# A change to a kernel

A Trainium2 kernel in raw Bass. Each change is traced through the code before it is run; then its result is given, and at the end why.

## The inputs

From the reference program:

~~~python
kernel_name = 'mk_adaln_ffn_d2_seqx_r8_b57a33'
~~~

The reference program's inputs, by name, type and shape:

~~~text
x: float32 [128, 32, 512]
cond_128: float32 [128, 128]
fside_S_0: float32 [32]
L0_cond_weight: float32 [32, 8, 9]
L0_cond_c_weight: float32 [32, 128]
L0_ffn_W_gate: float32 [512, 8]
L0_ffn_b_gate: float32 [8]
L0_ffn_W_e: float32 [8, 512, 512]
L0_ffn_b_e: float32 [8, 512]
L1_cond_W0: float32 [128, 128]
L1_cond_b0: float32 [128]
L1_cond_W1: float32 [128, 128]
L1_cond_b1: float32 [128]
L1_cond_W2: float32 [128, 8]
L1_cond_b2: float32 [8]
L1_cond_weight: float32 [8, 32, 32, 1]
L1_cond_bias_k: float32 [8, 32]
L1_ffn_qweight: int32 [64, 512]
L1_ffn_scales: float32 [512, 1]
L1_ffn_zeros: float32 [512, 1]
L1_ffn_bias: float32 [512]
~~~

## The kernel

This version passes the check below. Parts that the changes do not touch are left out, as marked.

~~~python
from contextlib import ExitStack
import numpy as np
import concourse.bass as bass
from concourse import mybir
F32 = mybir.dt.float32
BF16 = mybir.dt.bfloat16
F32R = mybir.dt.float32r
I32 = mybir.dt.int32
U32 = mybir.dt.uint32
ALU = mybir.AluOpType
ACT = mybir.ActivationFunctionType
AX = mybir.AxisListType
P = 128
N, C, L = 128, 32, 512
SUB = P // C
NG = N // SUB
TAPS, PAD, CG = 9, 4, 8
PH = L // P
B = 32
MH = P // B
SHIFTS = 3
KW = TAPS + 2 * (PH - 1)
E = 8
REGION = N * C + P
NT = (2 * N * C - E) // P + E
U = 4
XR = 4
RK = 2 * B
def live(i, n):
    return not isinstance(i, int) or 0 <= i < n
def wait(eng, sem, value):
    if not isinstance(value, int) or value > 0:
        eng.wait_ge(sem, value)
def stepped(eng, step, first, lo, hi, last):
    assert (hi - lo) % U == 0 and lo % U == 0
    for i in range(first, lo):
        step(i, i % U)
    with eng.Fori(0, (hi - lo) // U) as k:
        base = k * U + lo
        for j in range(U):
            step(base + j, j)
    for i in range(hi, last):
        step(i, i % U)
def ring_count(i, j, ring):
    return (i - j % ring) * (16 // ring) + 16
def build_program(nc, x, cond, fside, conv_w, ctx_w, w_gate, b_gate, w_e, b_e,
                  w0, b0, w1, b1, w2, b2, mix_w, mix_b, qweight, scales, zeros, bias, out):
    ctx = ExitStack()
    with ctx:
        def sb(name, shape, dt=F32):
            return ctx.enter_context(nc.sbuf_tensor(name, shape, dt))
        def sem(name):
            return ctx.enter_context(nc.semaphore(name))
        def dram(name, shape):
            return nc.dram_tensor(name, shape, F32, kind="Internal").ap()
        lists_d = dram("lists_d", (E * REGION, L))
# ... lines 57 to 78 left out
        ident = sb("ident", [P, P])
        before = sb("before", [P, P], BF16)
# ... lines 81 to 86 left out
        region = sb("region", [P, E])
        lane = sb("lane", [P, 1])
        base = sb("base", [P, E])
# ... lines 90 to 102 left out
        prefix = sb("prefix", [P, 4, 2 * E])
        tstart = sb("tstart", [P, E])
        offs = sb("offs", [P, E])
        doffs = sb("doffs", [P, E])
        mask = sb("mask", [P, E])
        mprod = sb("mprod", [P, E])
        tsum = sb("tsum", [P, 4])
        used = sb("used", [P, 1])
        tab_f = sb("tab_f", [P, 2])
        tab = sb("tab", [2, P], I32)
        tail_i = sb("tail_i", [1, E], I32)
        shift_e = sb("shift_e", [P, NG * 2])
        shift_s = sb("shift_s", [P, NG * 2])
        place_i = sb("place_i", [P, NG, 2], I32)
        gidx = sb("gidx", [P, U, 2], I32)
        cond_sb = sb("cond_sb", [N, P])
        condT = sb("condT", [P, N])
        cw_sb = sb("cw_sb", [C, P])
        cwT = sb("cwT", [P, C])
        fs_bc = sb("fs_bc", [P, C])
        ctx_sb = sb("ctx_sb", [N, C])
        w0_sb = sb("w0_sb", [P, P])
        w1_sb = sb("w1_sb", [P, P])
        w2_sb = sb("w2_sb", [P, E])
        b0_sb = sb("b0_sb", [P, 1])
        b1_sb = sb("b1_sb", [P, 1])
        b2_bc = sb("b2_bc", [P, E])
        mixb_w = sb("mixb_w", [E, C])
        g0 = sb("g0", [P, N])
        g1 = sb("g1", [P, N])
        att = sb("att", [N, E])
        att_m = sb("att_m", [N, 1])
        att_x = sb("att_x", [N, E])
        att_s = sb("att_s", [N, 1])
        att_r = sb("att_r", [N, 1])
        att_n = sb("att_n", [N, E])
        attT = sb("attT", [E, N])
        mixb_sb = sb("mixb_sb", [N, C])
        mixw_sb = ring_b[0:E, :, :].rearrange("k h n -> k (h n)")
# ... lines 142 to 159 left out
        terms_w = sb("terms_w", [RK, L], F32R)
        lane_i = sb("lane_i", [P, 1], I32)
        odd_i = sb("odd_i", [P, 1], I32)
        odd = sb("odd", [P, 1])
        even = sb("even", [P, 1])
        bank = [ctx.enter_context(nc.psum_tensor(f"bank{i}", [P, 512], F32)) for i in range(8)]
        ps_ph, ps_conv, ps_tok, ps_gate, ps_rank, ps_misc = (
            bank[1], bank[2:4], bank[4], bank[5], bank[6], bank[7])
        ps_exp = bank[2:4]
        ps_mix, ps_lin, ps_terms, ps_low = bank[4:6], bank[2:4], bank[6:8], bank[0:2]
        ident_ready = sem("ident_ready")
        pads_ready = sem("pads_ready")
        consts = sem("consts")
        mixbd_zero = sem("mixbd_zero")
        mixb_one = sem("mixb_one")
        wfull_zero = sem("wfull_zero")
        convw_in = sem("convw_in")
        cond_in = sem("cond_in")
        fs_in = sem("fs_in")
        gate_in = sem("gate_in")
        bg_in = sem("bg_in")
        mlp_in = sem("mlp_in")
# ... lines 182 to 210 left out
        rank_ready = sem("rank_ready")
        base_ready = sem("base_ready")
        row_ready = sem("row_ready")
        rowi_ready = sem("rowi_ready")
        scatter_go = sem("scatter_go")
        scattered = [sem(f"scattered{i}") for i in range(U)]
        table = sem("table")
        tab_done = sem("tab_done")
        tab_ready = sem("tab_ready")
        tail_out = sem("tail_out")
        place_ready = sem("place_ready")
        mlp_mm = sem("mlp_mm")
        mlp_ev = sem("mlp_ev")
        mix_out = sem("mix_out")
        mix_in = sem("mix_in")
        list_in = [sem(f"list_in{i}") for i in range(U)]
        lT_ready = sem("lT_ready")
        exp_done = sem("exp_done")
        sum_ready = sem("sum_ready")
# ... lines 230 to 251 left out
        N_CONSTS = 12
        N_NIBBLES = 7 + 4 * 2
        N_DEQ = N_NIBBLES + 3 + 3 + 3 + 9
        CTX_FIRST = 2 * P
        zeros_t = orow[:, 0, :]
        lo1, hi1 = U, NG - U
# ... lines 258 to 260 left out
        def _(sp):
# ... lines 262 to 270 left out
            sp.wait_ge(ctx_ready, 1)
            sp.dma_start(ctx_d, ctx_sb[:, :]).then_inc(ctx_out, 16)
            sp.wait_ge(ctx_out, 16)
            ctx_row = ctx_d.rearrange("(a n) c -> a (n c)", a=1)
            for i, cols in enumerate((slice(0, CTX_FIRST), slice(CTX_FIRST, N * C))):
                sp.dma_start(ctx_bc[:, cols], ctx_row[:, cols].to_broadcast((P, cols.stop - cols.start))).then_inc(ctx_in[i], 16)
            def load_we(e):
                return sp.dma_start(we[:, bass.ds(e, 1), :, :].rearrange("m a p n -> m (a p n)"),
                                    w_e[bass.ds(e, 1)].rearrange("a (m p) n -> m (a p n)", p=PH)).then_inc(we_in, 16)
            load_we(0)
            with sp.Fori(0, NG // XR - 1) as k:
                for j in range(XR):
                    sp.wait_ge(xT_ready, k * XR + j + 1)
                    sp.dma_start(xt[:, j, :], x_g[bass.ds(k * XR + XR + j, 1)].rearrange("a p l -> p (a l)")).then_inc(x_in[j], 16)
                load_we(k + 1)
            sp.wait_ge(table, 1)
            ends = [sp.alloc_register(f"end{e}") for e in range(E)]
            sp.load(ends, tail_i[0:1, :])
            for e in range(E):
                end = sp.snap(ends[e], min_val=e * REGION, max_val=(e + 1) * REGION - P)
                sp.dma_start(lists_d[bass.ds(end, P), :], zeros_t).then_inc(tail_out, 16)
            for s in scattered:
                sp.wait_ge(s, 32 * (NG // U))
            sp.wait_ge(tail_out, 16 * E)
            sp.wait_ge(tab_ready, 2)
            row_reg = sp.alloc_register("row_reg")
            def list_step(s, j):
                a = s + 3
                if live(a, NT):
                    ja = (j + 3) % U
                    sp.reg_load(row_reg, tab[0:1, bass.ds(a, 1)])
                    row = sp.snap(row_reg, min_val=0, max_val=E * REGION - P)
                    wait(sp, lT_ready, a - 3)
                    for mh in range(MH):
                        sp.dma_start(htok[mh * B:(mh + 1) * B, ja, :].rearrange("r (h n) -> r h n", h=MH),
                                     lists_d[bass.ds(row, P), mh * P:(mh + 1) * P].rearrange("(h r) n -> r h n", r=B)
                                     ).then_inc(list_in[ja], 16)
            stepped(sp, list_step, -3, lo2, hi2 - U, NT - 3)
            def row_step(g, j):
                a = g + 6
                if live(a, NG):
                    ja = (j + 6) % U
                    wait(sp, ya_ready, a - 3)
                    sp.dma_start(xt[:, ja, :], x_g[bass.ds(a, 1)].rearrange("a p l -> p (a l)")).then_inc(x3_in[ja], 16)
                if live(g, NG):
                    wait(sp, out_ready, g + 1)
                    sp.dma_start(out_g[bass.ds(g, 1)].rearrange("a p l -> p (a l)"), orow[:, j % 2, :]).then_inc(out_out[j % 2], 16)
            stepped(sp, row_step, -6, lo1, hi1 - U, NG)
            for s in out_out:
                sp.wait_ge(s, 16 * (NG // 2))
        @block.gpsimd
        def _(pool):
            pool.memset(ident[:, :], 0.0).then_inc(ident_ready, 1)
            pool.wait_ge(ident_ready, 1)
            pool.affine_select(out=ident[:, :], in_=ident[:, :], compare_op=ALU.not_equal, fill=1.0, base=0,
                               pattern=[[-1, P]], channel_multiplier=1).then_inc(ident_ready, 1)
            for edge in (0, P + 1):
                pool.memset(phases[:, :, :, edge:edge + 1], 0.0).then_inc(pads_ready, 1)
            pool.memset(wg[:, :, :], 0.0).then_inc(consts, 1)
            pool.memset(before[:, :], 1.0).then_inc(consts, 1)
            pool.wait_ge(consts, 2)
            pool.dma_start(wg[:, :, 0:E], w_gate.rearrange("(m p) e -> m p e", p=PH)).then_inc(gate_in, 16)
            pool.affine_select(out=before[:, :], in_=before[:, :], compare_op=ALU.is_ge, fill=0.0, base=-1,
                               pattern=[[1, P]], channel_multiplier=-1).then_inc(consts, 1)
            pool.memset(ones[:, :], 1.0).then_inc(consts, 1)
            exact = dict(allow_small_or_imprecise_dtypes=True)
            pool.iota(iota_e[:, :], pattern=[[1, E]], base=0, channel_multiplier=0, **exact).then_inc(consts, 1)
            pool.iota(region[:, :], pattern=[[REGION, E]], base=0, channel_multiplier=0, **exact).then_inc(consts, 1)
            pool.iota(base[:, :], pattern=[[REGION, E]], base=0, channel_multiplier=0, **exact).then_inc(consts, 1)
            pool.iota(lane[:, :], pattern=[[0, 1]], base=0, channel_multiplier=1, **exact).then_inc(consts, 1)
            pool.iota(lane_i[:, :], pattern=[[0, 1]], base=0, channel_multiplier=1).then_inc(consts, 1)
            pool.iota(cls[:, :], pattern=[[0, P // B], [1, B // 2], [0, 2]], base=0, channel_multiplier=0, **exact).then_inc(consts, 1)
            pool.memset(prefix[:, :, :], 0.0).then_inc(consts, 1)
            pool.memset(zeros_t, 0.0).then_inc(consts, 1)
            for dst, src in ((w0_sb[:, :], w0), (w1_sb[:, :], w1), (w2_sb[:, :], w2),
                             (b0_sb[:, :], b0.rearrange("(n a) -> n a", a=1)),
                             (b1_sb[:, :], b1.rearrange("(n a) -> n a", a=1)),
                             (b2_bc[:, :], b2.rearrange("(a e) -> a e", a=1).to_broadcast((P, E))),
                             (mixw_sb, mix_w.rearrange("k o i a -> k (o i a)")),
                             (mixb_w[:, :], mix_b)):
                pool.dma_start(dst, src).then_inc(mlp_in, 16)
            pool.memset(mix_bd[:, :, :], 0.0).then_inc(mixbd_zero, 1)
            def scatter_step(g, j):
                wait(pool, tok_ready, g + 1)
                wait(pool, rowi_ready, g + 1)
                pool.sem_inc(scatter_go, 1)
                for k in range(2):
                    pool.indirect_dma_start(lists_d, bass.IndirectOffsetOnAxis(ap=row_i[:, j, k:k + 1], axis=0),
                                            htok[:, j, :], None, bounds_check=E * REGION - 1,
                                            oob_is_err=False).then_inc(scattered[j], 16)
# ... lines 361 to 364 left out
            def gather(g, j):
                wait(pool, gidx_ready, g + 1)
                wait(pool, y_ready, g - 3)
                pool.sem_inc(gather_go, 1)
                for k in range(2):
                    pool.indirect_dma_start(found[:, j, k, :], None, result_d,
                                            bass.IndirectOffsetOnAxis(ap=gidx[:, j, k:k + 1], axis=0),
                                            bounds_check=NT * P - 1, oob_is_err=False).then_inc(gathered[j], 16)
            def step3(g, j):
                if live(g + 4, NG):
                    gather(g + 4, (j + 4) % U)
                a = g - 1
                if live(a, NG):
                    ja = (j - 1) % U
                    wait(pool, part_ready, a + 1)
                    wait(pool, out_out[ja % 2], (a - ja % 2) * 8)
                    pool.tensor_tensor(orow[:, ja % 2, :], part[:, ja, :], y_t[:, ja, :], ALU.add).then_inc(out_ready, 1)
            stepped(pool, step3, -4, lo1, hi1 - U, NG + 1)
        @block.scalar
        def _(act):
# ... lines 385 to 390 left out
            act.dma_start(zero_bc[:, :], zeros.rearrange("n a -> a n").to_broadcast((P, L))).then_inc(q_in, 16)
            act.dma_start(bias_bc[:, :], bias.rearrange("(a n) -> a n", a=1).to_broadcast((P, L))).then_inc(q_in, 16)
            act.dma_start(be_bc[:, :, :].rearrange("p e n -> p (e n)"),
                          b_e.rearrange("(a e) n -> a (e n)", a=1).to_broadcast((P, E * L))).then_inc(be_in, 16)
            def step1(g, j):
                a = g + 1
                if live(a, NG):
                    wait(act, ph_done, a + 1)
                    wait(act, conv_done, a - 1)
                    act.copy(phases[:, (j + 1) % 2, :, 1:P + 1].rearrange("k s (h l) -> k h s l", h=MH),
                             ps_ph[:, :].rearrange("k (h s l) -> k h s l", h=MH, s=SUB)).then_inc(ph_ready, 1)
                a = g - 1
                if live(a, NG):
                    ja = (j - 1) % U
                    wait(act, tok_done, a + 1)
                    wait(act, scattered[ja], (a - ja) * (32 // U))
                    act.copy(htok[:, ja, :].rearrange("t (h p l) -> t p h l", h=MH, p=PH),
                             ps_tok[:, :].rearrange("t (p h l) -> t p h l", p=PH, h=MH)).then_inc(tok_ready, 1)
            act.wait_ge(pads_ready, 2)
            stepped(act, step1, -1, lo1, hi1, NG + 1)
            act.wait_ge(mlp_in, 16 * 8)
            act.wait_ge(mlp_mm, 1)
            act.activation(g0[:, :], ps_misc[:, 0:N], ACT.Gelu, bias=b0_sb[:, 0:1]).then_inc(mlp_ev, 1)
            act.wait_ge(mlp_mm, 2)
            act.activation(g1[:, :], ps_misc[:, 0:N], ACT.Gelu, bias=b1_sb[:, 0:1]).then_inc(mlp_ev, 1)
            act.wait_ge(mlp_ev, 5)
            act.activation(att_x[:, :], att[:, :], ACT.Exp, accum_out=att_s[:, 0:1]).then_inc(mlp_ev, 1)
            act.wait_ge(mlp_ev, 11)
            act.dma_start(mixb_d, mixb_sb[:, :]).then_inc(mix_out, 16)
            act.dma_start(mix_d, mix_sb[:, :, :]).then_inc(mix_out, 16)
            def step2(s, j):
                a = s
                if live(a, NT):
                    wait(act, sum_ready, a + 1)
                    wait(act, result_out[j % 2], (a - j % 2) * 8)
                    act.activation(ring_b[:, j % 2, :], ring_a[:, j % 2, :], ACT.Relu, scale=0.5).then_inc(result_ready, 1)
                    wait(act, result_ready, a + 1)
                    act.dma_start(result_d[bass.ds(a * P, P), :], ring_b[:, j % 2, :]).then_inc(result_out[j % 2], 16)
            step2(0, 0)
            act.wait_ge(mixbd_zero, 1)
# ... lines 431 to 438 left out
            def step3(g, j):
# ... lines 440 to 444 left out
                if live(a, NG):
                    ja = (j + 1) % 2
                    wait(act, mixed_done, a + 1)
                    wait(act, lin_done, a - 1)
                    act.copy(high[:, ja, :], ps_mix[ja][:, :]).then_inc(high_ready, 1)
                a = g + 2
                if live(a, NG):
# ... lines 452 to 456 left out
                if live(a, NG):
                    ja = (j + 5) % U
                    wait(act, gathered[ja], (a - ja) * (32 // U))
                    act.copy(gidx[:, ja, :], place_i[:, bass.ds(a, 1), :].rearrange("p a k -> p (a k)")).then_inc(gidx_ready, 1)
            act.wait_ge(place_ready, 1)
            stepped(act, step3, -5, lo1, hi1 - U, NG)
        @block.vector
        def _(dve):
            dve.memset(wfull[:, :, :], 0.0).then_inc(wfull_zero, 1)
            dve.wait_ge(condT_done, 2)
            dve.tensor_copy(condT[:, :], ps_misc[:, 0:N]).then_inc(condT_ready, 1)
            dve.tensor_copy(cwT[:, :], ps_misc[:, N:N + C]).then_inc(condT_ready, 1)
            dve.wait_ge(ctx_mm, 1)
            dve.wait_ge(fs_in, 16)
            dve.tensor_tensor(ctx_sb[:, :], ps_misc[:, 0:C], fs_bc[:, :], ALU.add).then_inc(ctx_ready, 1)
            dve.wait_ge(convw_in, 16 * (C // CG))
            for s in range(SHIFTS):
# ... lines 474 to 477 left out
            dve.wait_ge(wT_done, 1)
            dve.tensor_copy(wconv[:, :, :, :].rearrange("k s p o -> k (s p o)"), bank[6][:, 0:SHIFTS * PH * C]).then_inc(wconv_ready, 1)
            deqs = [0]
            def deq_step(ins):
                deqs[0] += 1
                ins.then_inc(deq, 1)
                dve.wait_ge(deq, deqs[0])
            def pick_halves():
                half = orow[:, 1, :].bitcast(I32)
                odd_part = htok[:, 0, :]
                deq_step(dve.tensor_scalar(odd_i[:, :], lane_i[:, :], 1, None, ALU.bitwise_and))
                deq_step(dve.tensor_copy(odd[:, :], odd_i[:, :]))
                deq_step(dve.tensor_scalar(even[:, :], odd[:, :], -1.0, 1.0, ALU.mult, ALU.add))
                dve.wait_ge(q_in, 16 * 5)
                deq_step(dve.tensor_scalar(half, words[:, :], 16, None, ALU.logical_shift_right))
                deq_step(dve.tensor_scalar(odd_part, half, odd[:, 0:1], None, ALU.mult))
                deq_step(dve.tensor_scalar(half, words[:, :], 65535, None, ALU.bitwise_and))
                deq_step(dve.scalar_tensor_tensor(words[:, :], half, even[:, 0:1], odd_part, ALU.mult, ALU.add))
            def nibbles(j):
                nibble = orow[:, 1, :].bitcast(I32)
                deq_step(dve.tensor_scalar(nibble, words[:, :], 4 * j, 15, ALU.logical_shift_right, ALU.bitwise_and))
                deq_step(dve.tensor_copy(wq[:, j, :], nibble))
            def rank_masks():
                deq_step(dve.tensor_scalar(is_sum[:, :], cls[:, :], 0.0, None, ALU.is_equal))
                deq_step(dve.tensor_scalar(sel_b[:, :], cls[0:2, :], lane[0:2, 0:1], 1.0, ALU.subtract, ALU.is_equal))
                deq_step(dve.tensor_scalar(ones_r[:, :], cls[:, 0:RK], 0.0, 1.0, ALU.mult, ALU.add))
                deq_step(dve.tensor_scalar(cls_i[:, :], lane_i[:, :], B - 1, None, ALU.bitwise_and))
                deq_step(dve.tensor_scalar(cls_i[:, :], cls_i[:, :], 1, None, ALU.logical_shift_right))
                deq_step(dve.tensor_copy(cls_p[:, :], cls_i[:, :]))
                deq_step(dve.tensor_scalar(term[:, 0:1], cls_p[:, :], 0.0, -1.0, ALU.is_equal, ALU.mult))
                for k in range(1, 3):
                    deq_step(dve.tensor_scalar(term[:, k:k + 1], cls_p[:, :], float(k), None, ALU.is_equal))
# ... lines 510 to 512 left out
            def rank_sums():
                dve.wait_ge(colsum_done, 1)
                deq_step(dve.tensor_tensor(full, ps_low[0][0:RK, :], scale_bc[0:RK, :], ALU.mult))
                deq_step(dve.scalar_tensor_tensor(full, zero_bc[0:RK, :], float(-L), full, ALU.mult, ALU.add))
                deq_step(dve.tensor_scalar(full, full, term[0:RK, 1:2], None, ALU.mult))
            def rank_rows():
                deq_step(dve.scalar_tensor_tensor(full, zero_bc[0:RK, :], term[0:RK, 0:1], full, ALU.mult, ALU.add))
                deq_step(dve.scalar_tensor_tensor(full, bias_bc[0:RK, :], term[0:RK, 2:3], full, ALU.mult, ALU.add))
                deq_step(dve.tensor_copy(full_high.bitcast(F32R), full))
            def rank_split():
                deq_step(dve.tensor_tensor(full_low, full, full_high, ALU.subtract))
                deq_step(dve.tensor_scalar(full, full_high, even[0:RK, 0:1], None, ALU.mult))
                deq_step(dve.scalar_tensor_tensor(terms_w[:, :], full_low, odd[0:RK, 0:1], full, ALU.mult, ALU.add))
            def transpose_x(a, ja):
                wait(dve, x_in[ja], ring_count(a, ja, XR))
                wait(dve, ph_done, a - 1)
                dve.transpose(ring_a[:, ja % 2, :].rearrange("m (h q i) -> m q h i", h=MH, q=PH),
                              xt[:, ja, :].rearrange("c (h l q) -> c q h l", h=MH, q=PH)).then_inc(xT_ready, 1)
            transpose_x(0, 0)
            transpose_x(1, 1)
            dve.wait_ge(consts, N_CONSTS)
            pick_halves()
            dve.wait_ge(bg_in, 16)
            def step1(g, j):
                a, b = g - 1, g - 2
                ja, jb = (j - 1) % U, (j - 2) % U
                if isinstance(g, int) and g in (0, 2):
                    dve.wait_ge(ctx_in[g // 2], 16)
                if live(g, NG):
                    wait(dve, conv_done, g + 1)
                    wait(dve, tok_done, g - 1)
                    dve.tensor_tensor(hT[:, j % 2, :].rearrange("m (p s o) -> m s p o", p=PH, s=SUB),
                                      ps_conv[j % 2][:, :].rearrange("m (s p o) -> m s p o", s=SUB, p=PH),
                                      ctx_bc[:, bass.ds(g * P, P)].rearrange("m (s a o) -> m s a o", s=SUB, a=1).to_broadcast((P, SUB, PH, C)),
                                      ALU.add).then_inc(hT_ready, 1)
                if live(g + 2, NG):
                    transpose_x(g + 2, (j + 2) % U)
                if live(a, NG):
                    wait(dve, gate_done, a + 1)
                    dve.tensor_tensor(logit[:, :], ps_gate[:, 0:E], bg_bc[:, :], ALU.add).then_inc(logit_ready, 1)
                if live(b, NG):
                    wait(dve, rank_done, b + 1)
                    wait(dve, base_ready, b)
                    dve.tensor_tensor(rank[:, :], ps_rank[:, 0:E], base[:, :], ALU.add).then_inc(rank_ready, 1)
                if live(a, NG):
                    wait(dve, logit_ready, a + 1)
                if live(b, NG):
                    wait(dve, rank_ready, b + 1)
                    dve.tensor_tensor(base[:, :], base[:, :], ps_rank[:, E:2 * E], ALU.add).then_inc(base_ready, 1)
                if live(a, NG):
                    dve.max(top[:, :], logit[:, :]).then_inc(top_ready, 1)
                    wait(dve, top_ready, a + 1)
                if live(b, NG):
                    for k in range(2):
                        dve.scalar_tensor_tensor(picked[:, k, :], iota_e[:, :], expert_of[:, bass.ds(b, 1), k:k + 1].rearrange("p a k -> p (a k)"),
                                                 rank[:, :], ALU.is_equal, ALU.mult,
                                                 accum_out=row_of[:, bass.ds(b, 1), k:k + 1].rearrange("p a k -> p (a k)")).then_inc(row_ready, 1)
                if live(a, NG):
                    dve.max_index(topi[:, :], top[:, :], logit[:, :]).then_inc(topi_ready, 1)
                if live(b, NG):
                    wait(dve, row_ready, 2 * b + 2)
                    wait(dve, scattered[jb], (b - jb) * (32 // U))
                    dve.tensor_scalar(row_i[:, jb, :], row_of[:, bass.ds(b, 1), :].rearrange("p a k -> p (a k)"), 0.0, None, ALU.add).then_inc(rowi_ready, 1)
                if live(a, NG):
                    wait(dve, topi_ready, a + 1)
                    dve.tensor_scalar(expert_of[:, bass.ds(a, 1), :].rearrange("p a k -> p (a k)"), topi[:, 0:2], 0.0, None, ALU.add).then_inc(expert_ready, 1)
                    wait(dve, expert_ready, a + 1)
                    e1, e2 = (expert_of[:, bass.ds(a, 1), k:k + 1].rearrange("p a k -> p (a k)") for k in range(2))
                    dve.tensor_scalar(chosen1[:, :], iota_e[:, :], e1, None, ALU.is_equal).then_inc(chosen1_ready, 1)
                    wait(dve, chosen1_ready, a + 1)
                    wait(dve, rank_done, a - 3)
                    dve.scalar_tensor_tensor(chosen[:, ja, :], iota_e[:, :], e2, chosen1[:, :], ALU.is_equal, ALU.add).then_inc(chosen_ready, 1)
            stepped(dve, step1, 0, lo1, hi1, NG + 2)
            n = [0]
            def then(ins):
                n[0] += 1
                ins.then_inc(table, 1)
                dve.wait_ge(table, n[0])
            dve.wait_ge(base_ready, NG)
            then(dve.tensor_copy(tail_i[0:1, :], base[0:1, :]))
            then(dve.scalar_tensor_tensor(tcount[:, :], base[:, :], float(P - 1), region[:, :], ALU.add, ALU.subtract))
            then(dve.tensor_copy(tint[:, :], tcount[:, :]))
            then(dve.tensor_scalar(tshift[:, :], tint[:, :], 7, None, ALU.logical_shift_right))
            then(dve.tensor_copy(prefix[:, 0, E:], tshift[:, :]))
            for k in range(3):
                then(dve.tensor_tensor(prefix[:, k + 1, E:], prefix[:, k, E:], prefix[:, k, E - (1 << k):2 * E - (1 << k)], ALU.add))
            then(dve.tensor_tensor(tstart[:, :], prefix[:, 3, E:], prefix[:, 0, E:], ALU.subtract))
            then(dve.scalar_tensor_tensor(offs[:, :], tstart[:, :], float(-P), region[:, :], ALU.mult, ALU.add))
            then(dve.tensor_copy(doffs[:, 0:1], offs[:, 0:1]))
            then(dve.tensor_tensor(doffs[:, 1:E], offs[:, 1:E], offs[:, 0:E - 1], ALU.subtract))
            then(dve.tensor_scalar(used[:, :], prefix[:, 3, 2 * E - 1:2 * E], lane[:, 0:1], None, ALU.is_gt))
            then(dve.tensor_scalar(mask[:, :], tstart[:, :], lane[:, 0:1], None, ALU.is_le))
            then(dve.tensor_tensor(mprod[:, :], mask[:, :], doffs[:, :], ALU.mult))
            then(dve.tensor_reduce(tsum[:, 0:1], mprod[:, :], AX.X, ALU.add))
            then(dve.tensor_reduce(tsum[:, 1:2], mask[:, :], AX.X, ALU.add))
            then(dve.scalar_tensor_tensor(tsum[:, 2:3], lane[:, :], float(P), tsum[:, 0:1], ALU.mult, ALU.add))
            then(dve.tensor_scalar(tsum[:, 3:4], tsum[:, 1:2], -1.0, None, ALU.add))
            then(dve.tensor_scalar(tab_f[:, 0:2], tsum[:, 2:4], used[:, 0:1], None, ALU.mult))
            dve.sem_inc(tab_ready, 1)
            dve.wait_ge(tab_done, 1)
            dve.tensor_copy(tab[:, :], ps_misc[0:2, 256:256 + P]).then_inc(tab_ready, 1)
            dve.wait_ge(mlp_mm, 3)
            dve.tensor_tensor(att_n[:, :], ps_misc[:, 0:E], b2_bc[:, :], ALU.add).then_inc(mlp_ev, 1)
            dve.wait_ge(mlp_ev, 3)
            dve.tensor_reduce(att_m[:, :], att_n[:, :], AX.X, ALU.max).then_inc(mlp_ev, 1)
            dve.wait_ge(mlp_ev, 4)
            dve.tensor_scalar(att[:, :], att_n[:, :], att_m[:, 0:1], None, ALU.subtract).then_inc(mlp_ev, 1)
            dve.wait_ge(mlp_ev, 6)
            dve.reciprocal(att_r[:, :], att_s[:, :]).then_inc(mlp_ev, 1)
            dve.wait_ge(mlp_ev, 7)
            dve.tensor_scalar(att_n[:, :], att_x[:, :], att_r[:, 0:1], None, ALU.mult).then_inc(mlp_ev, 1)
            dve.wait_ge(mlp_mm, 4)
            dve.tensor_copy(attT[:, :], ps_misc[0:E, 0:N]).then_inc(mlp_ev, 1)
            for k in range(2):
                dve.wait_ge(mlp_mm, 5 + k)
                src = ps_mix[k][:, :].rearrange("n (o i) -> n i o", i=C)
                ins = dve.tensor_copy(mix_sb[:, :, k * 16:k * 16 + 16], src)
                if k == 0:
                    ins.then_inc(mlp_ev, 1)
                    dve.wait_ge(mlp_mm, 7)
                    dve.tensor_copy(mixb_sb[:, :], ps_misc[:, 0:C])
                else:
                    ins.then_inc(mlp_ev, 1)
            def find_places(first, last):
                rows2 = row_of[:, :, :].rearrange("p g k -> p (g k)")
                expert2 = expert_of[:, :, :].rearrange("p g k -> p (g k)")
                for e in range(first, last):
                    if e == 0:
                        then(dve.tensor_scalar(shift_s[:, :], expert2, 0.0, offs[:, 0:1], ALU.is_equal, ALU.mult))
                    else:
                        then(dve.tensor_scalar(shift_e[:, :], expert2, float(e), offs[:, e:e + 1], ALU.is_equal, ALU.mult))
                        then(dve.tensor_tensor(shift_s[:, :], shift_s[:, :], shift_e[:, :], ALU.add))
                if last == E:
                    dve.tensor_tensor(place_i[:, :, :].rearrange("p g k -> p (g k)"), rows2, shift_s[:, :], ALU.subtract).then_inc(place_ready, 1)
            dve.wait_ge(be_in, 16)
            dve.wait_ge(tail_out, 16 * E)
            def step2(s, j):
                a = s + 1
                if live(a, NT):
                    ja = (j + 1) % U
                    wait(dve, list_in[ja], (a - ja) * (64 // U) + 64)
                    wait(dve, exp_done, a - 1)
                    dve.transpose(hT[:, ja % 2, :].rearrange("m (p h r) -> m h p r", p=PH, h=MH),
                                  htok[:, ja, :].rearrange("r (h p l) -> r h p l", h=MH, p=PH)).then_inc(lT_ready, 1)
                if live(s, NT):
                    expert = dve.value_load(tab[1:2, bass.ds(s, 1)], min_val=0, max_val=E - 1)
                    wait(dve, exp_done, s + 1)
                    wait(dve, result_ready, s - 1)
                    dve.tensor_tensor(ring_a[:, j % 2, :], ps_exp[j % 2][:, :],
                                      be_bc[:, bass.ds(expert, 1), :].rearrange("p a n -> p (a n)"), ALU.add).then_inc(sum_ready, 1)
                if isinstance(s, int):
                    tasks = {0: rank_masks, 5: rank_sums, 6: rank_rows, 7: rank_split}
                    if s in tasks:
                        tasks[s]()
                    elif 1 <= s < 5:
                        nibbles(s - 1)
                    elif hi2 <= s < hi2 + 2:
                        find_places((s - hi2) * E // 2, (s - hi2 + 1) * E // 2)
# ... lines 671 to 673 left out
            def step3(g, j):
                a, b, c = g + 2, g + 1, g - 1
                ja, jb, jc = (j + 2) % U, (j + 1) % U, (j - 1) % U
                if live(c, NG):
                    wait(dve, lin_done, c + 1)
                    wait(dve, out_ready, c - 3)
                    dve.tensor_tensor(part[:, jc, :], ps_lin[jc % 2][:, :], scale_bc[:, :], ALU.mult).then_inc(scaled_ready, 1)
                if live(a, NG):
                    wait(dve, x3_in[ja], ring_count(a, ja, XR))
                    wait(dve, gathered[ja], (a - ja) * (32 // U) + 32)
                    wait(dve, out_ready, a - 3)
                    dve.tensor_tensor(y_t[:, ja, :], xt[:, ja, :], found[:, ja, 0, :], ALU.add).then_inc(ya_ready, 1)
                if live(c, NG):
                    wait(dve, scaled_ready, c + 1)
                    wait(dve, low_done, c + 1)
                    dve.tensor_tensor(part[:, jc, :], part[:, jc, :], ps_low[jc % 2][:, :], ALU.add).then_inc(part_ready, 1)
                if live(g, NG):
                    wait(dve, thigh_ready, g + 1)
                    lows = terms_t[B:RK, j % 2, :]
                    dve.tensor_tensor(lows, ps_terms[j % 2][B:RK, 0:P], lows.bitcast(F32), ALU.subtract).then_inc(tlow_ready, 1)
                if live(b, NG):
                    wait(dve, high_ready, b + 1)
                    wait(dve, lin_done, b - 1)
                    dve.tensor_tensor(low[:, jb % 2, :], ps_mix[jb % 2][:, :], high[:, jb % 2, :].bitcast(F32), ALU.subtract).then_inc(low_ready, 1)
                if live(a, NG):
                    wait(dve, ya_ready, a + 1)
                    wait(dve, ysum_ready, a - 1)
                    dve.scalar_tensor_tensor(y_t[:, ja, :], y_t[:, ja, :], 1.0, found[:, ja, 1, :], ALU.mult, ALU.add,
                                             accum_out=ysum[:, ja % 2:ja % 2 + 1]).then_inc(y_ready, 1)
            stepped(dve, step3, -2, lo1, hi1, NG + 1)
        @block.tensor
        def _(pe):
            pe.wait_ge(ident_ready, 2)
            pe.wait_ge(cond_in, 32)
            pe.transpose(ps_misc[:, 0:N], cond_sb[:, :], ident[:, :]).then_inc(condT_done, 1)
            pe.transpose(ps_misc[:, N:N + C], cw_sb[:, :], ident[0:C, 0:C]).then_inc(condT_done, 1)
            pe.wait_ge(condT_ready, 2)
            pe.matmul(ps_misc[:, 0:C], condT[:, :], cwT[:, :], start=True, stop=True).then_inc(ctx_mm, 1)
            pe.wait_ge(wsel_ready, 1)
            for s in range(SHIFTS):
                for p in range(PH):
                    at = (s * PH + p) * C
                    mm = pe.transpose(bank[6][:, at:at + C],
                                      wsel[:, s * PH + p, :, :].rearrange("o q i -> o (q i)"), ident[0:C, 0:C])
            mm.then_inc(wT_done, 1)
            def step1(g, j):
                if live(g, NG):
                    wait(pe, ph_ready, g + 1)
                    wait(pe, hT_ready, g - 1)
                    if isinstance(g, int) and g == 0:
                        pe.wait_ge(wconv_ready, 1)
                    for s in range(SUB):
                        for t in range(SHIFTS):
                            mm = pe.matmul(ps_conv[j % 2][:, s * P:(s + 1) * P], phases[:, j % 2, s, t:t + P],
                                           wconv[:, t, :, :].rearrange("k p o -> k (p o)"),
                                           start=(t == 0), stop=(t == SHIFTS - 1))
                    mm.then_inc(conv_done, 1)
                a = g + 1
                if live(a, NG):
                    wait(pe, xT_ready, a + 1)
                    wait(pe, ph_ready, a)
                    for h in range(MH):
                        mm = pe.transpose(ps_ph[:, h * P:(h + 1) * P], ring_a[:, (j + 1) % 2, h * P:(h + 1) * P], ident[:, :])
                    mm.then_inc(ph_done, 1)
                a = g - 1
                if live(a, NG):
                    ja = (j - 1) % U
                    wait(pe, hT_ready, a + 1)
                    wait(pe, logit_ready, a)
                    if isinstance(a, int) and a == 0:
                        pe.wait_ge(gate_in, 16)
                        pe.wait_ge(consts, N_CONSTS)
                    for p in range(PH):
                        mm = pe.matmul(ps_gate[:, 0:P], hT[:, ja % 2, p * P:(p + 1) * P], wg[:, p, :],
                                       start=(p == 0), stop=(p == PH - 1))
                    mm.then_inc(gate_done, 1)
                    wait(pe, tok_ready, a)
                    for p in range(PH):
                        mm = pe.transpose(ps_tok[:, p * P:(p + 1) * P], hT[:, ja % 2, p * P:(p + 1) * P], ident[:, :])
                    mm.then_inc(tok_done, 1)
                a = g - 2
                if live(a, NG):
                    ja = (j - 2) % U
                    wait(pe, chosen_ready, a + 1)
                    wait(pe, base_ready, a)
                    pe.matmul(ps_rank[:, 0:E], before[:, :], chosen[:, ja, :], start=True, stop=True)
                    pe.matmul(ps_rank[:, E:2 * E], ones[:, :], chosen[:, ja, :], start=True, stop=True).then_inc(rank_done, 1)
            stepped(pe, step1, -1, lo1, hi1, NG + 2)
            pe.wait_ge(mlp_in, 16 * 8)
            pe.matmul(ps_misc[:, 0:N], w0_sb[:, :], condT[:, :], start=True, stop=True).then_inc(mlp_mm, 1)
            pe.wait_ge(mlp_ev, 1)
            pe.matmul(ps_misc[:, 0:N], w1_sb[:, :], g0[:, :], start=True, stop=True).then_inc(mlp_mm, 1)
            pe.wait_ge(mlp_ev, 2)
            pe.wait_ge(tab_ready, 1)
            pe.transpose(ps_misc[0:2, 256:256 + P], tab_f[:, :], ident[:, :]).then_inc(tab_done, 1)
            pe.wait_ge(tab_ready, 2)
            pe.matmul(ps_misc[:, 0:E], g1[:, :], w2_sb[:, :], start=True, stop=True).then_inc(mlp_mm, 1)
            pe.wait_ge(mlp_ev, 8)
            pe.transpose(ps_misc[0:E, 0:N], att_n[:, :], ident[:, :]).then_inc(mlp_mm, 1)
            pe.wait_ge(mlp_ev, 9)
            for k in range(2):
                pe.matmul(ps_mix[k][:, :], attT[:, :], mixw_sb[:, k * 512:(k + 1) * 512], start=True, stop=True).then_inc(mlp_mm, 1)
            pe.matmul(ps_misc[:, 0:C], attT[:, :], mixb_w[:, :], start=True, stop=True).then_inc(mlp_mm, 1)
            pe.wait_ge(we_in, 16 * E)
            def step2(s, j):
                if live(s, NT):
                    expert = pe.value_load(tab[1:2, bass.ds(s, 1)], min_val=0, max_val=E - 1)
                    wait(pe, lT_ready, s + 1)
                    wait(pe, sum_ready, s - 1)
                    for p in range(PH):
                        mm = pe.matmul(ps_exp[j % 2][:, :], hT[:, j % 2, p * P:(p + 1) * P],
                                       we[:, bass.ds(expert, 1), p, :].rearrange("m a n -> m (a n)"),
                                       start=(p == 0), stop=(p == PH - 1))
                    mm.then_inc(exp_done, 1)
                if isinstance(s, int) and s == 5:
                    pe.wait_ge(deq, N_NIBBLES + 9)
                    for q in range(4):
                        mm = pe.matmul(ps_low[0][0:RK, :], ones_r[:, :], wq[:, q, :], start=(q == 0), stop=(q == 3))
                    mm.then_inc(colsum_done, 1)
# ... lines 793 to 795 left out
            def step3(g, j):
# ... lines 797 to 813 left out
                if live(a, NG):
# ... lines 815 to 817 left out
                    pe.matmul(terms, ysum_cols[:, ja % 2, :], mix_bd[:, bass.ds(a, 1), :].rearrange("c a t -> c (a t)"), start=True, stop=False)
                    pe.matmul(terms, sel_b[:, :], mixb_row[:, bass.ds(a * P, P)], start=False, stop=True).then_inc(terms_done, 1)
                if live(g, NG):
                    wait(pe, tlow_ready, g + 1)
                    wait(pe, part_ready, g - 1)
                    pe.matmul(ps_low[j % 2][:, :], terms_t[:, j % 2, :], terms_w[:, :], start=True, stop=True).then_inc(low_done, 1)
            stepped(pe, step3, -1, lo1, hi1, NG)
_INS = ['x', 'cond_128', 'fside_S_0', 'L0_cond_weight', 'L0_cond_c_weight', 'L0_ffn_W_gate', 'L0_ffn_b_gate',
# ... lines 826 to 828 left out
def kernel(**inputs):
# ... lines 830 to 833 left out
    for name in _INS:
        a = np.ascontiguousarray(inputs[name])
        arrays[f"in_{name}"] = a
        args.append(nc.dram_tensor(f"in_{name}", a.shape, mybir.dt.from_np(a.dtype), kind="ExternalInput").ap())
    result = nc.dram_tensor("out", (N, C, L), F32, kind="ExternalOutput").ap()
# ... lines 839 to 842 left out
~~~

## The check

Each version is built for the chip and then run in the instruction-level simulator with its race detector on. The run must end, and the outputs must be finite and agree with the reference within bounds. A version can fail by a data race, a semaphore race, a deadlock, NaN or inf, wrong values, a read of memory that it has not written, or a refusal by the build. The simulator fills memory that was never written with NaN and refuses most reads of bytes that still belong to an earlier tile.

## Change 1, to the kernel above

~~~diff
--- before.py
+++ after.py
@@ -21,7 +21,7 @@
 SHIFTS = 3
 KW = TAPS + 2 * (PH - 1)
 E = 8
-REGION = N * C + P
+REGION = P + N * C
 NT = (2 * N * C - E) // P + E
 U = 4
 XR = 4
@@ -110,7 +110,6 @@
         used = sb("used", [P, 1])
         tab_f = sb("tab_f", [P, 2])
         tab = sb("tab", [2, P], I32)
-        tail_i = sb("tail_i", [1, E], I32)
         shift_e = sb("shift_e", [P, NG * 2])
         shift_s = sb("shift_s", [P, NG * 2])
         place_i = sb("place_i", [P, NG, 2], I32)
@@ -166,6 +165,7 @@
         ps_ph, ps_conv, ps_tok, ps_gate, ps_rank, ps_misc = (
             bank[1], bank[2:4], bank[4], bank[5], bank[6], bank[7])
         ps_exp = bank[2:4]
+        ps_kernels = bank[0:2]
         ps_mix, ps_lin, ps_terms, ps_low = bank[4:6], bank[2:4], bank[6:8], bank[0:2]
         ident_ready = sem("ident_ready")
         pads_ready = sem("pads_ready")
@@ -217,7 +217,7 @@
         table = sem("table")
         tab_done = sem("tab_done")
         tab_ready = sem("tab_ready")
-        tail_out = sem("tail_out")
+        head_out = sem("head_out")
         place_ready = sem("place_ready")
         mlp_mm = sem("mlp_mm")
         mlp_ev = sem("mlp_ev")
@@ -277,21 +277,18 @@
             def load_we(e):
                 return sp.dma_start(we[:, bass.ds(e, 1), :, :].rearrange("m a p n -> m (a p n)"),
                                     w_e[bass.ds(e, 1)].rearrange("a (m p) n -> m (a p n)", p=PH)).then_inc(we_in, 16)
+            sp.wait_ge(consts, N_CONSTS)
+            for e in range(E):
+                sp.dma_start(lists_d[e * REGION:e * REGION + P, :], zeros_t).then_inc(head_out, 16)
             load_we(0)
             with sp.Fori(0, NG // XR - 1) as k:
                 for j in range(XR):
                     sp.wait_ge(xT_ready, k * XR + j + 1)
                     sp.dma_start(xt[:, j, :], x_g[bass.ds(k * XR + XR + j, 1)].rearrange("a p l -> p (a l)")).then_inc(x_in[j], 16)
                 load_we(k + 1)
-            sp.wait_ge(table, 1)
-            ends = [sp.alloc_register(f"end{e}") for e in range(E)]
-            sp.load(ends, tail_i[0:1, :])
-            for e in range(E):
-                end = sp.snap(ends[e], min_val=e * REGION, max_val=(e + 1) * REGION - P)
-                sp.dma_start(lists_d[bass.ds(end, P), :], zeros_t).then_inc(tail_out, 16)
+            sp.wait_ge(head_out, 16 * E)
             for s in scattered:
                 sp.wait_ge(s, 32 * (NG // U))
-            sp.wait_ge(tail_out, 16 * E)
             sp.wait_ge(tab_ready, 2)
             row_reg = sp.alloc_register("row_reg")
             def list_step(s, j):
@@ -335,8 +332,8 @@
             pool.memset(ones[:, :], 1.0).then_inc(consts, 1)
             exact = dict(allow_small_or_imprecise_dtypes=True)
             pool.iota(iota_e[:, :], pattern=[[1, E]], base=0, channel_multiplier=0, **exact).then_inc(consts, 1)
-            pool.iota(region[:, :], pattern=[[REGION, E]], base=0, channel_multiplier=0, **exact).then_inc(consts, 1)
-            pool.iota(base[:, :], pattern=[[REGION, E]], base=0, channel_multiplier=0, **exact).then_inc(consts, 1)
+            pool.iota(region[:, :], pattern=[[REGION, E]], base=P, channel_multiplier=0, **exact).then_inc(consts, 1)
+            pool.iota(base[:, :], pattern=[[REGION, E]], base=P, channel_multiplier=0, **exact).then_inc(consts, 1)
             pool.iota(lane[:, :], pattern=[[0, 1]], base=0, channel_multiplier=1, **exact).then_inc(consts, 1)
             pool.iota(lane_i[:, :], pattern=[[0, 1]], base=0, channel_multiplier=1).then_inc(consts, 1)
             pool.iota(cls[:, :], pattern=[[0, P // B], [1, B // 2], [0, 2]], base=0, channel_multiplier=0, **exact).then_inc(consts, 1)
@@ -406,15 +403,19 @@
                     wait(act, scattered[ja], (a - ja) * (32 // U))
                     act.copy(htok[:, ja, :].rearrange("t (h p l) -> t p h l", h=MH, p=PH),
                              ps_tok[:, :].rearrange("t (p h l) -> t p h l", p=PH, h=MH)).then_inc(tok_ready, 1)
+                if isinstance(g, int) and g >= hi1:
+                    if g == hi1:
+                        act.wait_ge(mlp_in, 16 * 8)
+                        act.wait_ge(mlp_mm, 1)
+                        act.activation(g0[:, :], ps_misc[:, 0:N], ACT.Gelu, bias=b0_sb[:, 0:1]).then_inc(mlp_ev, 1)
+                    if g == hi1 + 1:
+                        act.wait_ge(mlp_mm, 2)
+                        act.activation(g1[:, :], ps_misc[:, 0:N], ACT.Gelu, bias=b1_sb[:, 0:1]).then_inc(mlp_ev, 1)
+                    if g == hi1 + 3:
+                        act.wait_ge(mlp_ev, 5)
+                        act.activation(att_x[:, :], att[:, :], ACT.Exp, accum_out=att_s[:, 0:1]).then_inc(mlp_ev, 1)
             act.wait_ge(pads_ready, 2)
             stepped(act, step1, -1, lo1, hi1, NG + 1)
-            act.wait_ge(mlp_in, 16 * 8)
-            act.wait_ge(mlp_mm, 1)
-            act.activation(g0[:, :], ps_misc[:, 0:N], ACT.Gelu, bias=b0_sb[:, 0:1]).then_inc(mlp_ev, 1)
-            act.wait_ge(mlp_mm, 2)
-            act.activation(g1[:, :], ps_misc[:, 0:N], ACT.Gelu, bias=b1_sb[:, 0:1]).then_inc(mlp_ev, 1)
-            act.wait_ge(mlp_ev, 5)
-            act.activation(att_x[:, :], att[:, :], ACT.Exp, accum_out=att_s[:, 0:1]).then_inc(mlp_ev, 1)
             act.wait_ge(mlp_ev, 11)
             act.dma_start(mixb_d, mixb_sb[:, :]).then_inc(mix_out, 16)
             act.dma_start(mix_d, mix_sb[:, :, :]).then_inc(mix_out, 16)
@@ -533,11 +534,29 @@
             dve.wait_ge(consts, N_CONSTS)
             pick_halves()
             dve.wait_ge(bg_in, 16)
+            def mix_softmax(step):
+                if step == 3:
+                    dve.wait_ge(mlp_mm, 3)
+                    dve.tensor_tensor(att_n[:, :], ps_misc[:, 0:E], b2_bc[:, :], ALU.add).then_inc(mlp_ev, 1)
+                    dve.wait_ge(mlp_ev, 3)
+                    dve.tensor_reduce(att_m[:, :], att_n[:, :], AX.X, ALU.max).then_inc(mlp_ev, 1)
+                    dve.wait_ge(mlp_ev, 4)
+                    dve.tensor_scalar(att[:, :], att_n[:, :], att_m[:, 0:1], None, ALU.subtract).then_inc(mlp_ev, 1)
+                if step == 4:
+                    dve.wait_ge(mlp_ev, 6)
+                    dve.reciprocal(att_r[:, :], att_s[:, :]).then_inc(mlp_ev, 1)
+                    dve.wait_ge(mlp_ev, 7)
+                    dve.tensor_scalar(att_n[:, :], att_x[:, :], att_r[:, 0:1], None, ALU.mult).then_inc(mlp_ev, 1)
+                if step == 5:
+                    dve.wait_ge(mlp_mm, 4)
+                    dve.tensor_copy(attT[:, :], ps_misc[0:E, 0:N]).then_inc(mlp_ev, 1)
             def step1(g, j):
                 a, b = g - 1, g - 2
                 ja, jb = (j - 1) % U, (j - 2) % U
                 if isinstance(g, int) and g in (0, 2):
                     dve.wait_ge(ctx_in[g // 2], 16)
+                if isinstance(g, int) and g >= hi1:
+                    mix_softmax(g - hi1)
                 if live(g, NG):
                     wait(dve, conv_done, g + 1)
                     wait(dve, tok_done, g - 1)
@@ -589,7 +608,6 @@
                 ins.then_inc(table, 1)
                 dve.wait_ge(table, n[0])
             dve.wait_ge(base_ready, NG)
-            then(dve.tensor_copy(tail_i[0:1, :], base[0:1, :]))
             then(dve.scalar_tensor_tensor(tcount[:, :], base[:, :], float(P - 1), region[:, :], ALU.add, ALU.subtract))
             then(dve.tensor_copy(tint[:, :], tcount[:, :]))
             then(dve.tensor_scalar(tshift[:, :], tint[:, :], 7, None, ALU.logical_shift_right))
@@ -597,7 +615,7 @@
             for k in range(3):
                 then(dve.tensor_tensor(prefix[:, k + 1, E:], prefix[:, k, E:], prefix[:, k, E - (1 << k):2 * E - (1 << k)], ALU.add))
             then(dve.tensor_tensor(tstart[:, :], prefix[:, 3, E:], prefix[:, 0, E:], ALU.subtract))
-            then(dve.scalar_tensor_tensor(offs[:, :], tstart[:, :], float(-P), region[:, :], ALU.mult, ALU.add))
+            then(dve.scalar_tensor_tensor(offs[:, :], prefix[:, 3, E:], float(-P), base[:, :], ALU.mult, ALU.add))
             then(dve.tensor_copy(doffs[:, 0:1], offs[:, 0:1]))
             then(dve.tensor_tensor(doffs[:, 1:E], offs[:, 1:E], offs[:, 0:E - 1], ALU.subtract))
             then(dve.tensor_scalar(used[:, :], prefix[:, 3, 2 * E - 1:2 * E], lane[:, 0:1], None, ALU.is_gt))
@@ -611,21 +629,9 @@
             dve.sem_inc(tab_ready, 1)
             dve.wait_ge(tab_done, 1)
             dve.tensor_copy(tab[:, :], ps_misc[0:2, 256:256 + P]).then_inc(tab_ready, 1)
-            dve.wait_ge(mlp_mm, 3)
-            dve.tensor_tensor(att_n[:, :], ps_misc[:, 0:E], b2_bc[:, :], ALU.add).then_inc(mlp_ev, 1)
-            dve.wait_ge(mlp_ev, 3)
-            dve.tensor_reduce(att_m[:, :], att_n[:, :], AX.X, ALU.max).then_inc(mlp_ev, 1)
-            dve.wait_ge(mlp_ev, 4)
-            dve.tensor_scalar(att[:, :], att_n[:, :], att_m[:, 0:1], None, ALU.subtract).then_inc(mlp_ev, 1)
-            dve.wait_ge(mlp_ev, 6)
-            dve.reciprocal(att_r[:, :], att_s[:, :]).then_inc(mlp_ev, 1)
-            dve.wait_ge(mlp_ev, 7)
-            dve.tensor_scalar(att_n[:, :], att_x[:, :], att_r[:, 0:1], None, ALU.mult).then_inc(mlp_ev, 1)
-            dve.wait_ge(mlp_mm, 4)
-            dve.tensor_copy(attT[:, :], ps_misc[0:E, 0:N]).then_inc(mlp_ev, 1)
             for k in range(2):
                 dve.wait_ge(mlp_mm, 5 + k)
-                src = ps_mix[k][:, :].rearrange("n (o i) -> n i o", i=C)
+                src = ps_kernels[k][:, :].rearrange("n (o i) -> n i o", i=C)
                 ins = dve.tensor_copy(mix_sb[:, :, k * 16:k * 16 + 16], src)
                 if k == 0:
                     ins.then_inc(mlp_ev, 1)
@@ -645,7 +651,7 @@
                 if last == E:
                     dve.tensor_tensor(place_i[:, :, :].rearrange("p g k -> p (g k)"), rows2, shift_s[:, :], ALU.subtract).then_inc(place_ready, 1)
             dve.wait_ge(be_in, 16)
-            dve.wait_ge(tail_out, 16 * E)
+            dve.wait_ge(head_out, 16 * E)
             def step2(s, j):
                 a = s + 1
                 if live(a, NT):
@@ -716,6 +722,24 @@
                     mm = pe.transpose(bank[6][:, at:at + C],
                                       wsel[:, s * PH + p, :, :].rearrange("o q i -> o (q i)"), ident[0:C, 0:C])
             mm.then_inc(wT_done, 1)
+            def mix_layers(step):
+                if step == 0:
+                    pe.wait_ge(mlp_in, 16 * 8)
+                    pe.matmul(ps_misc[:, 0:N], w0_sb[:, :], condT[:, :], start=True, stop=True).then_inc(mlp_mm, 1)
+                if step == 1:
+                    pe.wait_ge(mlp_ev, 1)
+                    pe.matmul(ps_misc[:, 0:N], w1_sb[:, :], g0[:, :], start=True, stop=True).then_inc(mlp_mm, 1)
+                if step == 2:
+                    pe.wait_ge(mlp_ev, 2)
+                    pe.matmul(ps_misc[:, 0:E], g1[:, :], w2_sb[:, :], start=True, stop=True).then_inc(mlp_mm, 1)
+                if step == 4:
+                    pe.wait_ge(mlp_ev, 8)
+                    pe.transpose(ps_misc[0:E, 0:N], att_n[:, :], ident[:, :]).then_inc(mlp_mm, 1)
+                if step == 5:
+                    pe.wait_ge(mlp_ev, 9)
+                    for k in range(2):
+                        pe.matmul(ps_kernels[k][:, :], attT[:, :], mixw_sb[:, k * 512:(k + 1) * 512], start=True, stop=True).then_inc(mlp_mm, 1)
+                    pe.matmul(ps_misc[:, 0:C], attT[:, :], mixb_w[:, :], start=True, stop=True).then_inc(mlp_mm, 1)
             def step1(g, j):
                 if live(g, NG):
                     wait(pe, ph_ready, g + 1)
@@ -758,22 +782,11 @@
                     wait(pe, base_ready, a)
                     pe.matmul(ps_rank[:, 0:E], before[:, :], chosen[:, ja, :], start=True, stop=True)
                     pe.matmul(ps_rank[:, E:2 * E], ones[:, :], chosen[:, ja, :], start=True, stop=True).then_inc(rank_done, 1)
+                if isinstance(g, int) and g >= hi1:
+                    mix_layers(g - hi1)
             stepped(pe, step1, -1, lo1, hi1, NG + 2)
-            pe.wait_ge(mlp_in, 16 * 8)
-            pe.matmul(ps_misc[:, 0:N], w0_sb[:, :], condT[:, :], start=True, stop=True).then_inc(mlp_mm, 1)
-            pe.wait_ge(mlp_ev, 1)
-            pe.matmul(ps_misc[:, 0:N], w1_sb[:, :], g0[:, :], start=True, stop=True).then_inc(mlp_mm, 1)
-            pe.wait_ge(mlp_ev, 2)
             pe.wait_ge(tab_ready, 1)
             pe.transpose(ps_misc[0:2, 256:256 + P], tab_f[:, :], ident[:, :]).then_inc(tab_done, 1)
-            pe.wait_ge(tab_ready, 2)
-            pe.matmul(ps_misc[:, 0:E], g1[:, :], w2_sb[:, :], start=True, stop=True).then_inc(mlp_mm, 1)
-            pe.wait_ge(mlp_ev, 8)
-            pe.transpose(ps_misc[0:E, 0:N], att_n[:, :], ident[:, :]).then_inc(mlp_mm, 1)
-            pe.wait_ge(mlp_ev, 9)
-            for k in range(2):
-                pe.matmul(ps_mix[k][:, :], attT[:, :], mixw_sb[:, k * 512:(k + 1) * 512], start=True, stop=True).then_inc(mlp_mm, 1)
-            pe.matmul(ps_misc[:, 0:C], attT[:, :], mixb_w[:, :], start=True, stop=True).then_inc(mlp_mm, 1)
             pe.wait_ge(we_in, 16 * E)
             def step2(s, j):
                 if live(s, NT):
~~~

### Trace

1. The hunks in order.
 - `REGION = P + N * C`: same value, 4224.
 - `tail_i` removed; `ps_kernels = bank[0:2]` added; `tail_out` becomes `head_out`.
 - SP: eight static writes of `zeros_t` to rows `e*REGION .. +P`, after `consts >= N_CONSTS`. The register load and dynamic tail writes go.
 - Pool: `region` and `base` iotas start at P.
 - ACT: the two Gelus and the Exp move into step1 at g = hi1, hi1+1, hi1+3.
 - DVE: `mix_softmax` at steps 3, 4, 5 of step1; the `tail_i` copy goes; `offs` uses `prefix[:, 3, E:]` and `base`; the mix kernels are read from banks 0 and 1.
 - PE: `mix_layers` at the end of step1 for g >= hi1; the matmuls after the loop go; the table transpose stays.

2. Loop ranges. NG = 128/4 = 32, U = 4, hi1 = 28. ACT runs -1..32, so g = 28..32 covers offsets 0..4. DVE runs 0..33, offsets 0..5. PE runs -1..33, offsets 0..5. Every step named is reached: ACT 0, 1, 3; DVE 3, 4, 5; PE 0, 1, 2, 4, 5. In the middle loop g is an expression, so the `isinstance` guard skips it.

3. Index arithmetic. Each expert's list now starts at e*REGION+P, with zeros in front. With count c, tiles t = ceil(c/128), `tcount` = base + 127 - region = c + 127, shift 7 gives t. `prefix[3]` is the inclusive sum, `tstart` the exclusive one. `base` finally equals region + c, the end. `offs` = end - P*(tstart + t), so tile i of expert e lies at offs + P*i. The last tile starts at end - P and the first at end - P*t.

4. Does the first tile stay inside written rows? For c = 130, t = 2, first row = region + 130 - 256 = region - 126, inside the 128 zero rows. For c = 128 it is region itself. For c = 1 it is region - 127. For c = 0, t = 0, no tile. The unused tab entries are multiplied by `used` = 0, giving row 0, which is expert 0's head zeros: written. `doffs` differences telescope under `mask`, so tsum[0] = offs of the current expert even with empty ones. Rows read by used tiles are region-127 at lowest, and end - 1 at highest. Values stay below 2^24.

5. Places: result row = row_of - shift_s, `shift_s` = offs of the expert. Row_of - offs = P*i + position. For c = 130, the first token at region maps to 126 plus P*tstart: region - (region + 130 - P*(tstart+2)) = P*tstart + 126. Consistent with the gather bound NT*P - 1. Row_of comes from the accumulated rank + base. `before` uses a strict count of earlier lanes, so ranks begin at region. The max row is region + 4095 < (e+1)*REGION, in bounds. The host snap max `E*REGION - P` also holds.

6. Does `base` change before `offs` reads it? The last write is at b = 31, and `dve.wait_ge(base_ready, NG)` precedes the table. No later writer is printed. `tstart` still feeds `mask`, so it is not stale.

7. `zeros_t` is `orow[:, 0, :]`, zeroed by Pool among consts. Pool writes after the initial ones: memset before, wg (2), affine, ones, iota_e, region, base, lane, lane_i, cls, prefix, zeros = 12, so N_CONSTS = 12 means all complete. SP's wait covers zeros. Could the wait on consts be blocked by Pool? Pool's earlier waits are ident_ready and consts >= 2, both its own. SP holds earlier for ctx_ready and ctx_out; ctx_ready depends on loads before. Pool does not wait for SP. No cycle there. SP's x loads for rows 4 up follow this, but the wait ends independently. `orow[:,0]` is next written by DVE in step2 (`full_low` in `rank_split`); DVE waits `head_out >= 128` before step2 and pick_halves uses `orow[:, 1, :]`, so the old ordering is kept.

8. Do head writes and scatters collide? Scatters write rows from e*REGION+P on, head rows are below it: disjoint data. The race detector sees indirect writes over lists_d perhaps wholly. The old tail writes were issued while SP had waited only `table >= 1`, before the `scattered` waits, and so also unordered with scatters; tail rows there began at the end of the lists. That is after `base_ready` 32, while the final scatters could still be running. Both versions therefore run these concurrently with the scatters, on rows that never coincide. An out-of-bounds scatter row is impossible as in step 5. The list reads come after `head_out`, all `scattered`, and `tab_ready >= 2`.

9. mlp_ev increments. New order: g0 1, g1 2, att_n 3, att_m 4, att 5, Exp 6, reciprocal 7, att_n 8, attT 9, mix copies 10, 11. The chain is serial through mlp_mm 1..7. Each wait has one predecessor sequence, no concurrent alternative increments.

10. Deadlock test. PE 28: w0 after gate for a = 27 and rank for 26; the `mlp_in` loads come from Pool before scatters. ACT 28: at its end waits mlp_mm 1, PE g = 28 end. PE g = 28 needs ph_ready 29 (ACT g = 27), and transpose a = 29 needs ph_ready 29: held. It needs tok_ready 27 (a = 27 waits tok_ready 27, ACT g = 27 does a = 26 → 27): held. chosen_ready 27 comes from DVE g = 27. So PE 28 ends. PE 29: ph_ready 30 from ACT 28's start; tok_ready 28 from ACT 28 before the Gelu; then mlp_ev 1 from ACT 28. ACT 29 waits mlp_mm 2, PE 29: its front needs ph_ready 30, tok_ready 28, DVE hT_ready 29 (DVE 28), chosen_ready 28 (DVE 28). DVE 28 needs conv 29, tok_done 27, gate 28, rank 27. All PE ≤ 28. Closed. PE 30 waits mlp_ev 2 (ACT 29), then mlp_mm 3.

11. DVE 31 waits mlp_mm 3 at its front: PE 30 end, which needs hT_ready 30 (a = 29, DVE 29), chosen_ready 29 (DVE 29), base_ready 28 (DVE 29). Held. Then mlp_ev 3, 4 are its own. ACT 31 waits mlp_ev 5, DVE 31's front. ACT 31's earlier part needs tok_done 31 (a = 30), PE 31, which needs hT_ready 31 (DVE 30), chosen_ready 30 (DVE 30). Held. DVE 32 waits mlp_ev 6: ACT 31. PE 32 waits mlp_ev 8: DVE 32's front; PE 32's own front needs hT_ready 32 (DVE 31), tok_ready 31 (ACT 31), chosen_ready 31 (DVE 31). DVE 33 waits mlp_mm 4, PE 32. PE 33 waits mlp_ev 9 at its end, with chosen_ready 32 from DVE 32. No cycle.

12. Bank 7 (`ps_misc`): g0 reads, then w1 overwrites after mlp_ev 1, w2 after mlp_ev 2, transpose after 8, mixb after 9. The table transpose into 256..383 is now after PE 33 has issued kernels and mixb into bank 7 columns 0..31. DVE order: table, `tab_ready` 1, wait tab_done 1, `tensor_copy(tab)` from bank 7, then mix copies. PE: mixb matmul, waits tab_ready 1, transpose. tab_done 1 is the transpose's completion, and matmuls complete in program order, so DVE's read is after both. DVE later reads `ps_misc[:, 0:C]` after mlp_mm 7; PE writes nothing into bank 7 until step3. The transpose's flag clears bits of the bank, not data, as the Trainium skill's PSUM page says, so mixb survives.

13. Banks 0 and 1: bank 1 is `ps_ph`, ACT's last copy is a = 31 at g = 30, DVE reading none. PE 33's writes follow mlp_ev 9, hence DVE 33 ← PE 32 ← mlp_ev 8 ← mlp_ev 6 ← ACT 31, which follows ACT 30's copy; is that copy complete? ACT is FIFO, and PE 31's conv waited ph_ready 32, its completion. Bank 0: early users in printed code are `ps_low` from step2 s = 5. PE's step2 colsum into bank 0 waits `deq >= 24`, which DVE reaches in step2 after the mix copies. DVE's rank_masks begin after them. DVE copies complete? deq work on the same in-order queue; the mlp_ev 10 copy of bank 0 precedes a wait on mlp_mm 7 and many waits. In step1 bank 0 is used only by `mix_layers` at step 5, through `ps_kernels[0]`.

14. `mixw_sb` aliases `ring_b[0:E]`. ring_b is written in step2 by ACT after mlp_ev 11. Same span as before. `ring_a` is not aliased. `att_n` is rewritten in DVE 32 after mlp_ev 7, its readers complete. `condT` has no later writer. The mix matmuls are fp32, 512 columns, one bank each.

15. ACT's Exp and Gelu inside the loop use other tables only; cost, not values. Removing `tab_ready 2` before w2 loses an order between tab copy and ps_misc; w2 now precedes the table. `mixb_sb` copy carries no own increment on DVE, yet mlp_ev 11 comes from the later copy, as earlier.

16. Weighing: no failure found. The riskiest accesses are the static head writes beside the scatters, closed by disjoint rows, and bank 1's reuse, closed by `ph_ready` 32 and `mlp_ev` 9. The forecast is a pass, with residual doubt on unprinted lines.

Verdict before the run: it passes the check (chance of passing: 83 in 100).

### Result

The version read memory that it had not written, or went out of bounds.

~~~text
RuntimeError: Attempt to read data for sbuf tensor tab (id: 54) accessed memory that's uninitialized
~~~

## Trying a fix

The message says that a read of `tab` found bytes not yet written; it names no engine. The only write is DVE's `tensor_copy(tab[:, :], ...)`, whose completion raises `tab_ready` to 2. After the change PE waits for `tab_ready` 1, issues the table transpose, waits for `we_in` and, in `step2` at s = 0, runs `pe.value_load(tab[1:2, ...])` before any other wait. The copy itself waits for that transpose through `tab_done`, so the load overtakes it. The removed `pe.wait_ge(tab_ready, 2)` had held it back. A repair can put that wait between the transpose and PE's first load; directly after the transpose covers every load and the later bank 7 writes. SP has its own wait for 2, and DVE's loads likely follow `list_in`, which SP's loads raise after that wait.

~~~diff
--- before.py
+++ after.py
@@ -788,4 +788,5 @@
             pe.wait_ge(tab_ready, 1)
             pe.transpose(ps_misc[0:2, 256:256 + P], tab_f[:, :], ident[:, :]).then_inc(tab_done, 1)
+            pe.wait_ge(tab_ready, 2)
             pe.wait_ge(we_in, 16 * E)
             def step2(s, j):
~~~

With the wait, every PE load of `tab` follows the completed copy. No cycle arises: the copy needs only `tab_done` 1, from the transpose issued before the wait, and the table steps before it need nothing later from PE. `tab_ready` is raised exactly twice. The remaining risk is a second fault, in the static head writes, the reuse of banks 0 and 1, or left-out lines; the printed orders argue against one, so a pass is likely. Chance of passing: 89 in 100.

The patched version passed the check.

The pass confirms that PE's missing wait brought about the failure; the patched version was not run on a chip. The wait cures the fault and takes back only one removed line. PE again waits for the table copy, as the earlier code did, while the MLP steps stay inside the loop. That DVE's loads follow `list_in` rests partly on the left-out start of its step2; a direct `tab_ready` wait before DVE's step2 would state that order.

## Why change 1 failed

The rule comes from the code and the message: a register load of what another engine writes needs a wait that shows that write complete, on the loading engine or through a chain. Before the change PE had this twice over: its own `tab_ready` wait, and the `mlp_ev` 8 and 9 waits, whose DVE increments then stood behind the copy. On a chip too, engines synchronize only through semaphores, as the Trainium skill's big-picture page states, so a stale expert index could be used (not run).

The trace in hindsight. Step 15 went wrong: "Removing `tab_ready 2` before w2 loses an order between tab copy and ps_misc". It named the removed wait but asked only which `ps_misc` accesses it ordered, and was content that w2 now precedes the table. Listing everything PE does after the deleted line would have reached `expert = pe.value_load(tab[1:2, bass.ds(s, 1)]...)`, which stands before PE's `lT_ready` wait.

Step 12 followed the transpose to DVE's read of bank 7 but did not go on to who reads `tab`. Step 16 ranked the head writes and bank 1 as riskiest and never weighed `tab`.

To carry over. When code moved into a loop takes a wait with it or drops it, list every later read or write on that engine that the wait protected, register loads included, and find a remaining wait that precedes each and shows the access it conflicts with complete, directly or through a chain.
